# A change to a kernel

A Trainium2 kernel in raw Bass. Each change is traced through the code before it is run; then its result is given, and at the end why.

## The inputs

From the reference program:

~~~python
kernel_name = 'mk_flamingo_gated_d1_seqx_r4_95759a'
_drawn_inputs = setup_inputs
def setup_inputs(seed: int=0):
    np.random.seed(seed)
    _w = jnp.asarray
    def _rec_inputs():
        import jax
        import jax.numpy as jnp
        _rk = jax.random.key(seed)
        x = 7.22e-05 + 1 * jax.random.normal(jax.random.fold_in(_rk, 1), (16, 128, 512), jnp.float32)
        _lenS = 128 - jax.random.randint(jax.random.fold_in(_rk, 7), (16,), 0, max(1, 128 // 4) + 1, jnp.int32)
        _lenS2 = 128 - jax.random.randint(jax.random.fold_in(_rk, 8), (16,), 0, max(1, 128 // 4) + 1, jnp.int32)
        _ctx_2048P = jax.random.normal(jax.random.fold_in(_rk, 11), (16, 16, 512), jnp.float32)
        _ctx_2048c = jax.random.dirichlet(jax.random.fold_in(_rk, 511), 0.3 * jnp.ones((16,), jnp.float32), (16, 128))
        _ctx_2048t = jnp.einsum('bsk,bkd->bsd', _ctx_2048c, _ctx_2048P)
        _ctx_2048t = _ctx_2048t * jax.lax.rsqrt(jnp.mean(jnp.square(_ctx_2048t)) + 1e-12) * 0.953939
        ctx_2048 = 4.13588e-05 + 0.999923 * (_ctx_2048t + 0.3 * jax.random.normal(jax.random.fold_in(_rk, 611), (16, 128, 512), jnp.float32))
        _g = jax.random.normal(jax.random.fold_in(_rk, 9001), (2, 1), jnp.float32)
        _g = jnp.sign(_g) * jnp.maximum(jnp.abs(_g), 1.0) + (_g == 0) * 1.0
        g_xattn = _g[0]
        g_ffn = _g[1]
        return (x, ctx_2048, g_xattn, g_ffn)
    x, ctx_2048, g_xattn, g_ffn = _rec_inputs()
    def _L0_xattn_setup():
        import jax, jax.numpy as jnp
        import numpy as np
        N_HEAD = 8
        key = jax.random.key(seed)
        k1, k2, k3 = jax.random.split(key, 3)
        b, d, m = (4, 256, 512)
        c, n = (256, 512)
        q = jax.random.normal(k1, (b, d, m), dtype=jnp.float32)
        k = jax.random.normal(k2, (d // d * b, d, n), dtype=jnp.float32).reshape(b, d, n)
        v = jax.random.normal(k3, (b, c, n), dtype=jnp.float32)
        return {'q': q, 'k': k, 'v': v}
    _L0_xattn_all = _L0_xattn_setup()
    _L0_xattn_in = {k: v for k, v in _L0_xattn_all.items() if k in ()}
    del _L0_xattn_all
    def _L0_ffn_setup():
        import jax, jax.numpy as jnp
        import numpy as np
        B, S, H, E = (4, 512, 512, 8)
        key = jax.random.key(seed)
        k_x, k_wg, k_w, k_b = jax.random.split(key, 4)
        x = jax.random.normal(k_x, (B, S, H), dtype=jnp.float32)
        wg = jax.random.normal(k_wg, (H, E), dtype=jnp.float32) * (1.0 / np.sqrt(H))
        W = jax.random.normal(k_w, (E, H, H), dtype=jnp.float32) * (1.0 / np.sqrt(H))
        b = jax.random.normal(k_b, (E, H), dtype=jnp.float32) * 0.01
        return {'x': x, 'wg': wg, 'W': W, 'b': b}
    _L0_ffn_all = _L0_ffn_setup()
    _L0_ffn_in = {k: v for k, v in _L0_ffn_all.items() if k in ('wg', 'W', 'b')}
    del _L0_ffn_all
    return {'x': x, 'ctx_2048': ctx_2048, 'g_xattn': g_xattn, 'g_ffn': g_ffn, 'L0_ffn_wg': _L0_ffn_in['wg'], 'L0_ffn_W': _L0_ffn_in['W'], 'L0_ffn_b': _L0_ffn_in['b']}
def setup_inputs(seed=0):
    import zlib
    import numpy as np
    out = dict(_drawn_inputs(seed))
    spreads = {}
    factors = {'L0_ffn_b': 8.0}
    for name, (base, spread) in spreads.items():
        noise = np.random.default_rng([zlib.crc32(name.encode()), seed]).standard_normal(out[name].shape)
        drawn = base * np.exp(spread * noise) if base else spread * noise
        out[name] = jnp.asarray(drawn.astype(out[name].dtype))
    for name, factor in factors.items():
        out[name] = (out[name] * factor).astype(out[name].dtype)
    return out
~~~

## The kernel

This version passes the check below. Parts that the changes do not touch are left out, as marked.

~~~python
import concourse.bass as bass
from concourse import mybir
from contextlib import ExitStack
F32, BF16, I32, U32 = mybir.dt.float32, mybir.dt.bfloat16, mybir.dt.int32, mybir.dt.uint32
ALU = mybir.AluOpType
ACT = mybir.ActivationFunctionType
AX = mybir.AxisListType
NB, ROWS, DM = 16, 128, 512
NH, DH = 8, 16
NG, NJ = 2, 4
NC = DM // 128
STEPS = NG * NC
# ... lines 13 to 16 left out
KS = TERMS * DH
KA = 128
EPS = 1e-5
NE = 8
NT = NB * ROWS
CAP = NT
TILE, ENTRY = 128, 32
WIDE = 16
NSLOT = NT // TILE + NE - 1
GROUPS = ((0, 8), (8, 12), (12, 14), (14, 16))
ROUTED = (9, 13, 15, None)
RANKED = (10, 14, 15, None)
def full_tiles(batches):
    return -(-(batches * ROWS - (TILE - 1) * NE) // TILE)
PHASES = ((1, 0, full_tiles(12)), (2, full_tiles(12), full_tiles(14) - full_tiles(12)),
          (3, full_tiles(14), NSLOT - full_tiles(14)))
FIRST_LATE = PHASES[2][1]
NONE = 2 * NT
REC = 2 * DM
# ... lines 36 to 42 stand in the diff
           "t30", "t31", "t32", "t33", "t40", "t41", "t42", "turn0", "t43", "t50", "t51", "t52", "t53",
           "t60", "t61", "t62", "t63", "t70", "t71", "t72", "t73", "rows")
SLOT = {e: (1, 0, 2)[n % 3] for n, e in enumerate(ENTRIES)}
NUMBER = {name: n for n, name in enumerate(e for e in ENTRIES if e[0] == "t" and e[:4] != "turn")}
def holder(name, route, rows, rows_in_last):
    here = ENTRIES[:ENTRIES.index(name)]
    for e in reversed(here):
        if SLOT[e] == SLOT[name] and (e != "route" or route) and (e != "rows" or rows):
            return e, 0
    for e in reversed(ENTRIES):
        if SLOT[e] == SLOT[name] and e != "route" and (e != "rows" or rows_in_last):
            return e, RING_BATCH
def phase_of(s):
    return next(n for n, (_, first, slots) in enumerate(PHASES) if first <= s < first + slots)
class Batch:
    def __init__(self, i, p):
        self.i, self.p = i + p // 2, p % 2
        self.b = self.i * 2 + self.p
    def known(self, b):
        return isinstance(self.b, int) and self.b == b
    def plus(self, n):
        return Batch(self.i, self.p + n) if n >= 0 else Batch(self.i - 1, self.p + n + 2)
# ... lines 65 to 67 left out
    def add(self, op):
        op.then_inc(self.sem, 1)
        self.n += 1
    def settle(self):
        self.eng.wait_ge(self.sem, self.base + self.n)
def wait(eng, sem, value):
    if not isinstance(value, int) or value > 0:
        eng.wait_ge(sem, value)
def stand_alone(eng):
    eng.nop(nofuse=True)
# ... lines 78 to 83 left out
def build(nc, x_rows, x_perm, k_perm, v_t, w_t, wg_t, bias, g_attn, g_ffn, out):
    ctx = ExitStack()
    with ctx:
        def sb(name, shape, dt=F32):
            return ctx.enter_context(nc.sbuf_tensor(name, shape, dt))
        def sem(name):
            return ctx.enter_context(nc.semaphore(name))
        parts_dram = nc.dram_tensor("parts_dram", [NB, 2, NP, ROWS, DM], BF16, kind="Internal").ap()
        recs_dram = nc.dram_tensor("recs_dram", [NT, REC], F32, kind="Internal").ap()
        table_dram = nc.dram_tensor("table_dram", [NE * CAP, WIDE], I32, kind="Internal").ap()
# ... lines 94 to 96 left out
        earlier = sb("earlier", [128, 128], BF16)
# ... lines 98 to 106 left out
        minus = sb("minus", [128, 1])
# ... lines 108 to 112 left out
        none_i = sb("none_i", [128, 256], I32)
        wg_sb = sb("wg_sb", [128, NC, NE])
        w_sb = sb("w_sb", [128, NC, NE, DM])
# ... lines 116 to 181 left out
        ps_scores = ctx.enter_context(nc.psum_tensor("ps_scores", [128, 2, 2, DM], F32))
        ps_ring = ctx.enter_context(nc.psum_tensor("ps_ring", [128, 3, DM], F32))
# ... lines 184 to 187 left out
        table_set = sem("table_set")
# ... lines 189 to 192 left out
        w_loaded = sem("w_loaded")
# ... lines 194 to 198 left out
        pool_const = sem("pool_const")
# ... lines 200 to 211 left out
        ranks_full, ranks_taken = sem("ranks_full"), sem("ranks_taken")
        shift_ready = sem("shift_ready")
        scores_ready, exp_done, pv_done = sem("scores_ready"), sem("exp_done"), sem("pv_done")
        low_read, high_read = sem("low_read"), sem("high_read")
        low_turned, high_turned = sem("low_turned"), sem("high_turned")
        inverted, spread = sem("inverted"), sem("spread")
        recip_ready, x1_done = sem("recip_ready"), sem("x1_done")
# ... lines 219 to 230 left out
        rec_in = [sem(f"rec_in{r}") for r in range(NREC)]
        f_xt_full, f_xt_ready = sem("f_xt_full"), sem("f_xt_ready")
        y_full, y_ready = sem("y_full"), sem("y_ready")
        y_stored = [sem(f"y_stored{r}") for r in range(NREC)]
# ... lines 235 to 237 left out
        POOL_CONSTS = 15
        block = ctx.enter_context(nc.Block())
        rows_bank, route_bank, last_bank = ps_ring[:, SLOT["rows"]], ps_ring[:, SLOT["route"]], ps_ring[:, 1]
        def turned_bank(s):
            return ps_xt[:, s % 2] if s > 0 else ps_ring[:, 0]
# ... lines 243 to 259 left out
        def _(sp):
            def load_rows_keys(B):
                wait(sp, rest_ready, B.b * 2)
                if not isinstance(B.b, int):
                    stand_alone(sp)
                sp.dma_start(xp_in[:], x_perm[bass.ds(B.b, 1)].rearrange("o p m -> (o p) m")).then_inc(xk_in, 16)
                sp.dma_start(k_in[:], k_perm[bass.ds(B.b, 1)].rearrange("o p m -> (o p) m")).then_inc(xk_in, 16)
            def load_values(B):
                wait(sp, v_ready, B.b)
                if not isinstance(B.b, int):
                    stand_alone(sp)
                sp.dma_start(v_in[:].rearrange("p c g j d -> p (c g j d)"),
                             v_t[bass.ds(B.b, 1)].rearrange("o p m -> (o p) m")).then_inc(v_loaded, 16)
            def load_residual(B):
                wait(sp, low_added if not B.known(NB - 1) else x1_done, B.b)
                if not isinstance(B.b, int):
                    stand_alone(sp)
                sp.dma_start(x_in[:], x_rows[bass.ds(B.b, 1)].rearrange("o p m -> (o p) m")).then_inc(x_loaded, 16)
# ... lines 278 to 287 left out
            def load_stack(B, g):
                wait(sp, parts_out, B.b * 16)
                if not isinstance(B.b, int):
                    stand_alone(sp)
                wait(sp, scores_ready, B.b * (2 * STEPS) + (STEPS * (g + 1) - 4 * STEPS))
                if not isinstance(B.b, int):
                    stand_alone(sp)
# ... lines 295 to 299 left out
            def store_recips(B, g):
                wait(sp, recips_in[g], B.b * (16 * NJ))
                if not isinstance(B.b, int):
                    stand_alone(sp)
                sp.wait_ge(sums_inverted[g], B.b + 1)
                stand_alone(sp)
                sp.dma_start(recip_dram[g].rearrange("j (t c) -> (j t) c", c=DM // 32), sums[:, g]).then_inc(recips_out[g], 16)
            def spread_recips(B, g):
                wait(sp, (low_added, x1_done)[g], B.b)
                if not isinstance(B.b, int):
                    stand_alone(sp)
                sp.wait_ge(recips_out[g], B.b * 16 + 16)
                stand_alone(sp)
                for j in range(NJ):
                    at = 32 * j + g * DH
                    sp.dma_start(scale[at:at + DH, g], recip_dram[g, j].partition_broadcast(DH)).then_inc(recips_in[g], 16)
            def load_shift(B, g):
                sp.wait_ge(shift_ready, B.b * 2 + (g + 1))
                if not isinstance(B.b, int):
                    stand_alone(sp)
# ... lines 320 to 330 stand in the diff
                sp.dma_start(recs_dram[bass.ds(B.b * ROWS, ROWS)], rec[:, B.p]).then_inc(rec_out[B.p], 16)
            load_rows_keys(Batch(0, 0))
            sp.dma_start(gates[:, 0:1], g_attn.partition_broadcast(128)).then_inc(consts_in, 16)
# ... lines 334 to 350 left out
            for g in range(NG):
                load_stack(Batch(0, 1), g)
            load_values(Batch(0, 1))
# ... lines 354 to 375 stand in the diff
                if B.known(0):
                    sp.wait_ge(dve_const, DVE_CONSTS)
                if not isinstance(B.b, int) or B.b + 2 < NB:
                    load_stack(B.plus(2), 0)
                if not B.known(NB - 1):
                    load_shift(B.plus(1), 0)
                if not isinstance(B.b, int) or B.b + 4 < NB:
                    load_rows_keys(B.plus(4))
# ... lines 384 to 391 stand in the diff
                        for s in range(2):
# ... lines 393 to 402 stand in the diff
            for r in range(NREC):
                sp.wait_ge(y_stored[r], 16 * len(range(r, NSLOT, NREC)))
        @block.gpsimd
        def _(pool):
            chain = Chain(pool, pool_chain)
            steps = [lambda: nc.gpsimd.memset(identity[:], 0.0),
# ... lines 409 to 415 left out
                     lambda: nc.gpsimd.memset(minus[:], -1.0),
                     lambda: nc.gpsimd.iota(none_i[:], [[0, 256]], base=NONE, channel_multiplier=0),
# ... lines 418 to 423 left out
                     lambda: nc.gpsimd.iota(entries[:].rearrange("p b o -> p (b o)"), [[0, NB * WIDE]], base=0,
                                            channel_multiplier=0),
                     lambda: nc.gpsimd.iota(entries[:, :, 0], [[ROWS, NB]], base=0, channel_multiplier=1),
                     lambda: nc.gpsimd.iota(slot_tokens[:].rearrange("p q o -> p (q o)"), [[0, ENTRY * WIDE]], base=NONE,
# ... lines 428 to 430 left out
            assert len(steps) == POOL_CONSTS
            for n, step in enumerate(steps):
                step().then_inc(pool_const, 1)
                pool.wait_ge(pool_const, n + 1)
            def rstd(B, stats, mv, rs, done, scale):
                pool.wait_ge(stats, B.b + 1)
                stand_alone(pool)
                chain.add(nc.gpsimd.tensor_scalar(rs[:, 0:1], mv[:, 1:2], EPS, scale, ALU.add, ALU.mult))
# ... lines 439 to 447 stand in the diff
            def rstd2(B):
                wait(pool, xn2_ready, B.b)
                rstd(B, ln2_stats, mv2, rs2, ln2_rstd, 1.0)
            def copy_values(B):
                pool.wait_ge(v_loaded, B.b * 16 + 16)
                wait(pool, pv_done, (B.b - 1) * STEPS)
                stand_alone(pool)
                chain.add(nc.gpsimd.tensor_copy(v_ones[:, B.p, :, 0, :, 0:DH], v_in[:, :, 0]))
                nc.gpsimd.tensor_copy(v_ones[:, B.p, :, 1, :, DH:2 * DH], v_in[:, :, 1]).then_inc(v_ready, 1)
            def rests(B):
                for n, (s, src) in enumerate(((1, k_in), (0, qn))):
                    pool.wait_ge(high_cast, B.b * 2 + (n + 1))
                    wait(pool, low_ready, B.b * 2)
                    nc.gpsimd.tensor_tensor(resid[:, s], src[:], parts[:, s, 0], ALU.subtract).then_inc(rest_ready, 1)
            def lows(B):
# ... lines 463 to 466 left out
                pool.dma_start(parts_dram[bass.ds(B.b, 1)].rearrange("o s t p m -> p (o s t) m"),
                               parts[:].rearrange("p s t m -> p (s t) m")).then_inc(parts_out, 16)
            def add_low(B):
                pool.wait_ge(low_read, B.b + 1)
                stand_alone(pool)
                pool.wait_ge(recips_in[0], B.b * (16 * NJ) + 16 * NJ)
                stand_alone(pool)
                wait(pool, rec_out[B.p], B.i * 16)
                if not isinstance(B.b, int):
                    stand_alone(pool)
                chain.add(nc.gpsimd.tensor_tensor(rec[:, B.p, DM:2 * DM], low_num[:], scale[:, 0], ALU.mult))
# ... lines 478 to 481 left out
            def add_high(B):
                pool.wait_ge(high_read, B.b + 1)
# ... lines 484 to 523 left out
            def spread_sums(B, g):
                pool.wait_ge(inverted, (B.b - TURNED) * 2 + (g + 1))
                if g == 0:
                    wait(pool, recip_ready, B.b - TURNED)
                to = 0 if g == 0 else DH
                nc.gpsimd.tensor_copy(recip_turned[:].rearrange("p (t c) -> p t c", c=32)[:, :, to:to + DH],
                                      recip[:, g].unsqueeze(2).to_broadcast([128, DM // 32, DH])).then_inc(spread, 1)
            def read_slots(phase):
                if phase > 0:
                    pool.wait_ge(cols_ready, phase)
                    chain.add(nc.gpsimd.iota(slot_tokens[:, :, 0], [[0, ENTRY]], base=NONE, channel_multiplier=0))
                    chain.settle()
                pool.wait_ge(slots_ready, phase + 1)
                pool.wait_ge(table_out, 16 * GROUPS[PHASES[phase][0]][1])
                pool.indirect_dma_start(slot_tokens[:].rearrange("p q o -> p (q o)"), None, table_blocks,
                                        bass.IndirectOffsetOnAxis(ap=slot_block[:, 0:1], axis=0),
                                        bounds_check=NE * CAP // ENTRY - 1, oob_is_err=False).then_inc(tokens_in, 16)
# ... lines 541 to 543 left out
            def gather(s):
                phase, r = phase_of(s), s % NREC
                wait(pool, y_ready, s - (NREC - 1))
                group, first, _ = PHASES[phase]
# ... lines 548 to 551 left out
            def scatter(s):
                phase, r = phase_of(s), s % NREC
                col = s - PHASES[phase][1]
                pool.wait_ge(y_ready, s + 1)
                pool.indirect_dma_start(out, bass.IndirectOffsetOnAxis(ap=token_cols[:, phase, col:col + 1], axis=0),
                                        y_out[r], None,
                                        bounds_check=NT - 1, oob_is_err=False).then_inc(y_stored[r], 16)
# ... lines 559 to 573 left out
            def end(B):
# ... lines 575 to 577 left out
                read_slots(0)
# ... lines 579 to 581 left out
                for s in range(NREC):
                    gather(s)
                number_places(2)
# ... lines 585 to 591 stand in the diff
                split_maxima(B, 1)
                load_shift(B, 1)
                if prep:
                    rstd1(B.plus(3))
                if B.known(RANKED[1]):
# ... lines 597 to 610 left out
                if B.known(RANKED[0]):
                    pool.wait_ge(table_set, 16)
                    number_places(0)
                if isinstance(B.b, int) and RANKED[0] <= B.b < RANKED[0] + 3:
                    first = 3 * (B.b - RANKED[0])
                    store_tokens(first, min(first + 3, GROUPS[0][1]))
                if not by_transfer(B):
                    spread_sums(B, 0)
# ... lines 619 to 628 stand in the diff
                if s + NREC == FIRST_LATE:
# ... lines 630 to 640 stand in the diff
                act.wait_ge(ln1_rstd, B.b + 1)
                wait(act, rest_ready, B.b * 2)
                nc.scalar.activation(qn[:], xp_in[:], ACT.Identity, bias=rs1[:, 2:3], scale=rs1[:, 1:2]).then_inc(qn_ready, 1)
            def norm2(B):
                act.wait_ge(ln2_rstd, B.b + 1)
                nc.scalar.activation(rec[:, B.p, 0:DM], rec[:, B.p, DM:2 * DM], ACT.Identity, bias=rs2[:, 2:3],
                                     scale=rs2[:, 1:2]).then_inc(xn2_ready, 1)
# ... lines 648 to 650 left out
            def cast_high(B, s):
                src, ready, value = ((qn, qn_ready, B.b + 1), (k_in, xk_in, B.b * 32 + 32))[s]
                act.wait_ge(ready, value)
                wait(act, parts_out, B.b * 16 - 16)
                if B.known(1):
# ... lines 656 to 661 left out
            def read_low(B):
                act.wait_ge(pv_done, B.b * STEPS + NC)
                wait(act, low_added, B.b)
# ... lines 665 to 670 stand in the diff
                first, end = GROUPS[group]
                act.wait_ge(top_ready, group + 1)
                nc.scalar.activation(gate_exp[:, first:end], below_top[:, first:end], ACT.Exp).then_inc(gate_summed, 1)
            def evacuate(s, bank):
                act.wait_ge(f_xt_full, s + 1)
                wait(act, y_full, s - 1)
                nc.scalar.copy(f_xt[:, s % 2].rearrange("p c n -> p (c n)"), bank).then_inc(f_xt_ready, 1)
            def take_maxima(B, g):
                act.wait_ge(turned_full, turned(B, g))
                stand_alone(act)
                wait(act, shift_in[g], B.b * 48)
                if not isinstance(B.b, int):
                    stand_alone(act)
                nc.scalar.copy(shift[:, g], ps_ring[0:NJ * NC, SLOT[("turn0", "turn1")[g]], 0:128]).then_inc(turned_taken, 1)
            def take_low_sums(B):
                act.wait_ge(low_read, B.b + 1)
                stand_alone(act)
                act.dma_start(sums[:, 0], low_num[DH:128:32].rearrange("j (t c) -> j t c", c=DM // 32)).then_inc(sums_in[0], 16)
            def take_high_sums(B, rows):
                if 0 in rows:
                    act.wait_ge(high_read, B.b + 1)
                    stand_alone(act)
# ... lines 693 to 695 left out
            def exps(B, k, between=None):
                for jp in range(2):
                    if jp == 1 and between:
                        between()
                    act.wait_ge(scores_ready, B.b * (2 * STEPS) + (2 * k + jp + 1))
                    if jp == 0:
                        wait(act, pv_done, B.b * STEPS + (k - 1))
# ... lines 703 to 717 left out
            def emit(B, prev, prev2, nxt, prep):
                end = B.known(NB - 1)
                for k in range(STEPS):
# ... lines 721 to 747 left out
                    for group in range(2):
                        if k == 2 and B.known(ROUTED[group]):
# ... lines 750 to 752 left out
                    if k == 5 and end:
                        norm2(B.plus(-1))
                    if k == 7 and prev:
                        take_rows(B.plus(-1))
            rounds(act, emit)
# ... lines 758 to 767 stand in the diff
        def _(dve):
            chain = Chain(dve, dve_chain)
            first_steps = [lambda: nc.vector.memset(stacks[KS:KA, 0].rearrange("p s g j m -> p (s g j m)"), 0.0)]
            steps = [lambda: nc.vector.memset(low_half[:], 0.0)]
            steps += [lambda j=j: nc.vector.memset(low_half[32 * j:32 * j + DH], 1.0) for j in range(NJ)]
            steps += [lambda: nc.vector.tensor_scalar(high_half[:], low_half[:], -1.0, 1.0, ALU.mult, ALU.add),
# ... lines 774 to 778 left out
            steps += [lambda: nc.vector.tensor_scalar(low_gate[:], low_half[:], gates[:, 2:3], None, ALU.mult),
                      lambda: nc.vector.tensor_scalar(high_gate[:], high_half[:], gates[:, 2:3], None, ALU.mult),
# ... lines 781 to 786 left out
            def set_constants(steps, first):
                for n, step in enumerate(steps):
                    step().then_inc(dve_const, 1)
                    dve.wait_ge(dve_const, first + n + 1)
            def maximum(base, k, c):
# ... lines 792 to 794 left out
                nc.vector.tensor_reduce(neg_max[:, g, j, c:c + 1], ps_ring[:, SLOT[tile]], AX.X, ALU.max,
                                        negate=True).then_inc(ring_free, 1)
            def take_first_maxima():
                dve.wait_ge(turned_full, 1)
                nc.vector.tensor_copy(shift[:, 0], ps_ring[0:NJ * NC, 0, 0:128]).then_inc(turned_taken, 1)
# ... lines 800 to 802 left out
            def mean1(B):
                chain.settle()
                stand_alone(dve)
                nc.vector.bn_aggr(mv1[:], st1[:]).then_inc(ln1_stats, 1)
            def read_last_low(B):
                dve.wait_ge(pv_done, B.b * STEPS + NC)
                dve.wait_ge(x1_done, B.b)
                nc.vector.tensor_scalar(low_num[:], ps_pv[:], low_only[:], None, ALU.mult).then_inc(low_read, 1)
            def invert_taken(B, g):
                of = 16 * (1, NJ)[g]
# ... lines 813 to 819 stand in the diff
            def invert_sums(B, g):
                dve.wait_ge((low_turned, high_turned)[g], B.b - TURNED + 1)
                wait(dve, spread, (B.b - TURNED) * 2 + (g - 1))
                at = DH if g == 0 else 0
                nc.vector.reciprocal(recip[:, g], den_turned[:, g].rearrange("p (t c) -> p t c", c=32)[:, :, at]
                                     ).then_inc(inverted, 1)
            def turn_back(B):
                dve.wait_ge(spread, (B.b - TURNED) * 2 + 2)
                wait(dve, x1_done, B.b)
# ... lines 829 to 832 left out
            def mean2(B):
                chain.settle()
                stand_alone(dve)
                nc.vector.bn_aggr(mv2[:], st2[:]).then_inc(ln2_stats, 1)
            def take_logits(B):
                dve.wait_ge(logits_full, B.b + 1)
                for group in range(2):
                    if B.known(RANKED[group] - 2):
                        dve.wait_ge(ranks_full, group + 1)
                nc.vector.tensor_copy(logits[:, bass.ds(B.b, 1)].rearrange("p o e -> p (o e)"),
                                      route_bank[:, 0:NE]).then_inc(logits_taken, 1)
            def wide(ap, n, e):
                return ap.unsqueeze(2).to_broadcast([128, n, e])
            def each(ap, n):
                return ap.unsqueeze(1).to_broadcast([128, n, NE])
            def find_experts(group):
                first, end = GROUPS[group]
# ... lines 850 to 863 left out
            def take_ranks(group, bank):
                first, end = GROUPS[group]
# ... lines 866 to 870 left out
                nc.vector.tensor_tensor(count[:], count[:], bank[:, n * NE:(n + 1) * NE], ALU.add).then_inc(ranks_taken, 1)
            def find_places(group):
                of = slice(*GROUPS[group])
                dve.wait_ge(ranks_taken, group + 1)
# ... lines 875 to 877 left out
            def find_gates(group):
# ... lines 879 to 884 left out
                nc.vector.tensor_scalar(entries[:, of, 1].bitcast(F32), gate_inv[:, of], gates[:, 3:4], None,
                                        ALU.mult).then_inc(gates_found, 1)
# ... lines 887 to 904 left out
            def find_blocks(phase):
# ... lines 906 to 917 left out
                wait(dve, tokens_in, 16 * phase)
                nc.vector.scalar_tensor_tensor(slot_block[:], slot_f[:, 1:2], float(TILE // ENTRY), part[:], ALU.mult,
                                               ALU.add).then_inc(slots_ready, 1)
            def name_experts(phase):
                chain.add(nc.vector.reduce_sum(slot_f[:, 0:1], passed[:], AX.X))
                chain.settle()
                chain.add(nc.vector.tensor_scalar(expert_wide[:], slot_f[:, 0:1].to_broadcast([128, 32]), float(NE - 1),
                                                  None, ALU.min))
                chain.settle()
                chain.add(nc.vector.transpose(expert_cols[:], expert_wide[:]))
                chain.settle()
                nc.vector.tensor_copy(slot_expert[:, phase], expert_cols[:]).then_inc(expert_ready, 1)
            def take_tiles(phase):
                chain.add(nc.vector.tensor_tensor(skip[:], tiles[:], ends[:], ALU.subtract))
                chain.settle()
                chain.add(nc.vector.tensor_scalar(skip[:], skip[:], float(PHASES[phase][2]), 0.0, ALU.add, ALU.max))
                chain.settle()
                chain.add(nc.vector.tensor_tensor(skip[:], skip[:], tiles[:], ALU.min))
                chain.settle()
                chain.add(nc.vector.tensor_tensor(taken[:, 0:NE], taken[:, 0:NE], skip[:], ALU.add))
                chain.settle()
            def take_columns(phase):
                dve.wait_ge(tokens_in, 16 * (phase + 1))
                chain.add(nc.vector.transpose(token_cols[:, phase], slot_tokens[:, :, 0]))
                chain.settle()
                nc.vector.transpose(gate_cols[:, phase], slot_tokens[:, :, 1].bitcast(F32)).then_inc(cols_ready, 1)
            def add_bias(s):
                phase, r = phase_of(s), s % NREC
                col = s - PHASES[phase][1]
                if col == 0:
                    dve.wait_ge(expert_ready, phase + 1)
                if s == 0:
                    dve.wait_ge(bias_in, 16 * 4)
                e = nc.vector.value_load(slot_expert[0:1, phase, col:col + 1], min_val=0, max_val=NE - 1)
                dve.wait_ge(rec_in[r], 16 * (s // NREC + 1))
                chain.add(nc.vector.scalar_tensor_tensor(
                    recs_in[r][:, DM:2 * DM], biases.rearrange("p (e n) -> p e n", e=NE)[:, bass.ds(e, 1)]
                    .rearrange("p o n -> p (o n)"), gate_cols[:, phase, col:col + 1], recs_in[r][:, DM:2 * DM],
                    ALU.mult, ALU.add))
            def combine(s, bank):
# ... lines 958 to 961 left out
                wait(dve, y_stored[r], s // NREC * 16)
                nc.vector.scalar_tensor_tensor(y_out[r], bank, gate_cols[:, phase, col:col + 1],
                                               recs_in[r][:, DM:2 * DM], ALU.mult, ALU.add).then_inc(y_ready, 1)
# ... lines 965 to 983 left out
            dve.wait_ge(pool_const, POOL_CONSTS)
# ... lines 985 to 995 left out
            def add_attention(B):
                dve.wait_ge(high_read, B.b + 1)
                chain.add(nc.vector.tensor_tensor(num[:], low_num[:], high_num[:], ALU.add))
                chain.settle()
                dve.wait_ge(recip_ready, B.b - TURNED + 1)
                dve.wait_ge(x_loaded, B.b * 16 + 16)
                dve.wait_ge(rec_out[B.p], B.i * 16)
                chain.add(nc.vector.tensor_tensor(num[:], num[:], den[:], ALU.mult))
# ... lines 1004 to 1007 left out
            def end(B):
# ... lines 1009 to 1012 left out
                take_logits(B.plus(-2))
# ... lines 1014 to 1016 left out
                take_columns(0)
                take_ranks(2, ps_ring[:, 0, RANK_AT:])
# ... lines 1019 to 1021 left out
                take_tiles(0)
                count_tiles(1)
                read_last_low(B)
# ... lines 1025 to 1032 stand in the diff
                base = ring_base(B)
                for k in range(STEPS):
                    for c in range(NC):
                        at = k, c
                        maximum(base, k, c)
                        if prep and at == (0, 3):
                            stats1(B.plus(3))
                        if prev2 and at == (0, 3):
                            take_logits(B.plus(-2))
                        for group in range(2):
                            if B.known(RANKED[group]) and at == (0, 3):
                                take_ranks(group, route_bank[:, RANK_AT:])
                        if prep and at == (0, 3):
                            mean1(B.plus(3))
                        if prev:
                            attended = B.plus(-1)
                            if at == (2, 0):
                                invert_taken(attended, 1)
                            if at == (5, 2):
                                stats2(attended)
                            if at == (5, 3):
                                mean2(attended)
                        if by_transfer(B):
                            if at == (6, 3):
                                invert_taken(B, 0)
                        else:
                            if at == (4, 3):
                                turn_sums(B, 0)
                            if at == (7, 1):
                                invert_sums(B, 0)
                        for group in range(2):
                            if B.known(ROUTED[group]) and at == (1, 1):
                                find_experts(group)
                            if B.known(RANKED[group]) and at == (1, 1):
                                find_places(group)
                            if B.known(RANKED[group]) and at == (1, 3):
                                find_gates(group)
            rounds(dve, emit, lambda: (chain, chain.n, DVE_BATCH))
# ... lines 1071 to 1097 stand in the diff
                held, ago = holder(name, prev2, prev, prev2)
                if held == "rows":
                    pe.wait_ge(rows_taken, B.b - 1)
                elif held == "route":
                    pe.wait_ge(logits_taken, B.b - 1)
                    for group in range(2):
                        if B.known(RANKED[group]):
                            pe.wait_ge(ranks_taken, group + 1)
                elif held == "turn1":
                    wait(pe, turned_taken, turned(B.plus(-1) if ago else B, 1))
                elif held == "turn0":
                    wait(pe, turned_taken, turned(B if ago else B.plus(1), 0))
                else:
                    wait(pe, ring_free, ring_base(B) + (NUMBER[held] + 1 - ago))
            def scores_for_max(B, prev, prev2, k, chunks):
# ... lines 1113 to 1116 left out
                for c in chunks:
                    tile = f"t{k}{c}"
                    take_slot(B, tile, prev, prev2)
                    nc.tensor.matmul(ps_ring[:, SLOT[tile]], q_stack[0:KS, into.p, g, j, c * 128:(c + 1) * 128],
                                     k_stack[0:KS, into.p, g, j], start=True, stop=True).then_inc(ring_full, 1)
            def turn_maxima(g, slot):
                nc.tensor.transpose(ps_ring[0:NJ * NC, slot, 0:128], neg_max[:, g].rearrange("p j c -> p (j c)"),
                                    identity[:]).then_inc(turned_full, 1)
            def scores(B, k, jp):
# ... lines 1126 to 1132 left out
                wait(pe, exp_done, B.b * (2 * STEPS) + (2 * k + jp - 1))
                for j in (2 * jp, 2 * jp + 1):
                    last = nc.tensor.matmul(ps_scores[:, jp, j % 2], k_stack[0:KA, B.p, g, j, c * 128:(c + 1) * 128],
                                            q_stack[0:KA, B.p, g, j], start=True, stop=True)
                last.then_inc(scores_ready, 1)
            def values(B, k):
                g, c = divmod(k, NC)
                pe.wait_ge(exp_done, B.b * (2 * STEPS) + (2 * k + 2))
                if k == 0:
                    pe.wait_ge(v_ready, B.b + 1)
                if c == 0:
                    if g == 0:
                        wait(pe, high_read, B.b)
                        if B.known(NB - 1):
                            pe.wait_ge(high_turned, B.b - TURNED)
                    elif B.known(NB - 1):
                        pe.wait_ge(turned_taken, turned(B, 1))
                    else:
                        pe.wait_ge(low_read, B.b + 1)
                        if not by_transfer(B):
                            pe.wait_ge(low_turned, B.b - TURNED + 1)
                into = last_bank if B.known(NB - 1) and g == 1 else ps_pv
                for j in range(NJ):
                    last = nc.tensor.matmul(into[32 * j:32 * j + 32], v_ones[:, B.p, c, g, j], probs[:, k % 2, j],
                                            start=c == 0, stop=c == NC - 1)
                last.then_inc(pv_done, 1)
            def turn_rows(B):
                pe.wait_ge(xn2_ready, B.b + 1)
                if isinstance(B.b, int) and B.b > RANKED[1] - 1:
                    pe.wait_ge(logits_taken, B.b)
                for c in range(NC):
                    last = nc.tensor.transpose(rows_bank[:, c * 128:(c + 1) * 128], rec[:, B.p, c * 128:(c + 1) * 128],
                                               identity[:])
                last.then_inc(rows_full, 1)
            def route(B):
                pe.wait_ge(rows_taken, B.b + 1)
                if isinstance(B.b, int) and B.b > RANKED[1] - 2:
                    pe.wait_ge(logits_taken, B.b)
                for c in range(NC):
                    last = nc.tensor.matmul(route_bank[:, 0:NE], xt[:, c], wg_sb[:, c], start=c == 0, stop=c == NC - 1)
                last.then_inc(logits_full, 1)
            def rank(group, bank):
                first, end = GROUPS[group]
                n = end - first
                pe.wait_ge(onehot_ready, group + 1)
                wait(pe, ranks_taken, group)
                for b in range(n):
                    nc.tensor.matmul(bank[:, n * NE:(n + 1) * NE], ones_bf[:], onehot[:, first + b], start=b == 0,
                                     stop=b == n - 1)
                nc.tensor.matmul(bank[:, 0:n * NE], earlier[:], onehot[:, first:end].rearrange("p b e -> p (b e)"),
                                 start=True, stop=False)
                for b in range(n - 1):
                    last = nc.tensor.matmul(bank[:, (b + 1) * NE:n * NE].rearrange("p (b e) -> p b e", e=NE), ones_bf[:],
                                            onehot[:, first + b:first + b + 1].to_broadcast([128, n - 1 - b, NE]),
                                            start=False, stop=b == n - 2)
                last.then_inc(ranks_full, 1)
            def turn_slot(s, bank):
                pe.wait_ge(rec_in[s % NREC], 16 * (s // NREC + 1))
                for c in range(NC):
# ... lines 1192 to 1198 stand in the diff
                if col == 0:
                    pe.wait_ge(expert_ready, phase + 1)
                e = nc.tensor.value_load(slot_expert[0:1, phase, col:col + 1], min_val=0, max_val=NE - 1)
# ... lines 1202 to 1209 stand in the diff
                last.then_inc(y_full, 1)
            pe.wait_ge(pool_const, POOL_CONSTS)
            pe.wait_ge(dve_const, STACK_CONSTS)
            pe.wait_ge(consts_in, 16 * 3)
            for n in range(START_PAIRS):
# ... lines 1215 to 1218 left out
                wait(pe, start_free, n - 1)
                for c in (2 * h, 2 * h + 1):
                    last = nc.tensor.matmul(ps_scores[:, n % 2, c % 2], q_stack[0:KS, 0, g, j, c * 128:(c + 1) * 128],
                                            k_stack[0:KS, 0, g, j], start=True, stop=True)
                last.then_inc(start_full, 1)
# ... lines 1224 to 1226 left out
            def emit(B, prev, prev2, nxt, prep):
                for k in range(STEPS):
# ... lines 1229 to 1232 left out
                    if k == 1 and not nxt:
                        route(B.plus(-2))
                    if nxt:
                        scores_for_max(B, prev, prev2, k, (1, 2))
                    if k == 0:
                        if B.known(0):
                            pe.wait_ge(start_free, START_PAIRS)
                        wait(pe, ring_free, ring_base(B) + (NUMBER["t00"] + 1 if nxt else 0))
# ... lines 1241 to 1246 left out
                    elif prev:
                        values(B.plus(-1), STEPS - 1)
                    if k == 3 and B.known(RANKED[2]):
                        pe.wait_ge(ring_free, ring_base(B))
                        rank(2, ps_ring[:, 0, RANK_AT:])
                    if nxt:
                        scores_for_max(B, prev, prev2, k, (3,))
                    if k == 7 and prev:
# ... lines 1255 to 1263 stand in the diff
                        for group in range(2):
                            if B.known(RANKED[group]):
                                rank(group, route_bank[:, RANK_AT:])
            pe.wait_ge(dve_const, DVE_CONSTS)
# ... lines 1268 to 1293 stand in the diff
    from concourse import mybir as mb
    from concourse.bass_utils import run_bass_kernel_spmd as run
    x = np.ascontiguousarray(x)
# ... lines 1297 to 1299 left out
    arrays = {
# ... lines 1301 to 1304 left out
        "w_t": np.asarray(L0_ffn_W).transpose(2, 0, 1).reshape(NC, 128, NE * DM).transpose(1, 0, 2)
# ... lines 1306 to 1319 left out
~~~

## The check

Each version is built for the chip and then run in the instruction-level simulator with its race detector on. The run must end, and the outputs must be finite and agree with the reference within bounds. A version can fail by a data race, a semaphore race, a deadlock, NaN or inf, wrong values, a read of memory that it has not written, or a refusal by the build. The simulator fills memory that was never written with NaN and refuses most reads of bytes that still belong to an earlier tile.

## Change 1, to the kernel above

~~~diff
--- before.py
+++ after.py
@@ -36,7 +36,7 @@
 NREC = 4
 MAGIC = 1.5 * 2.0 ** 23
 RING_BATCH = 32
-DVE_BATCH, POOL_BATCH = 2, 15
+DVE_BATCH, POOL_BATCH = 2, 13
 TURNED = 14
 RANK_AT = 64
 ENTRIES = ("t00", "t01", "t02", "turn1", "t03", "route", "t10", "t11", "t12", "t13", "t20", "t21", "t22", "t23",
@@ -320,11 +320,14 @@
                 for t in range(NP):
                     sp.dma_start(q_stack[KS + t:KS + t + 1, B.p, g].rearrange("o j (c m) -> o (j c) m", c=NC),
                                  shift_parts[:, g, t]).then_inc(shift_in[g], 16)
-            def load_weights(first, pieces):
+            def load_weight(B):
                 n = NC * NE * DM // NB
-                for piece in range(first, first + pieces):
-                    sp.dma_start(w_sb[:].rearrange("p c e n -> p (c e n)")[:, piece * n:(piece + 1) * n], w_t[piece]
-                                 ).then_inc(w_loaded, 16)
+                sp.dma_start(w_sb[:].rearrange("p c e n -> p (c e n)")[:, bass.ds(B.b * n, n)],
+                             w_t[bass.ds(B.b, 1)].rearrange("o p n -> (o p) n")).then_inc(w_loaded, 16)
+            def clear_table():
+                sp.wait_ge(pool_const, POOL_CONSTS)
+                sp.dma_start(table_dram.rearrange("(k h p) o -> k h (p o)", h=WIDE // 2, p=256 // WIDE),
+                             none_i[:].unsqueeze(1).to_broadcast([128, WIDE // 2, 256])).then_inc(table_set, 16)
             def store_record(B):
                 sp.wait_ge(xn2_ready, B.b + 1)
                 stand_alone(sp)
@@ -354,22 +357,19 @@
             sp.wait_ge(pads_in, 16)
             load_shift(Batch(0, 0), 0)
             load_rows_keys(Batch(1, 1))
+            clear_table()
+            load_weight(Batch(0, 0))
             def emit(B, prev, prev2, nxt, prep):
                 if prev and nxt:
                     load_stack(B.plus(1), 1)
                 if prev and by_transfer(B.plus(-1)):
                     store_recips(B.plus(-1), 1)
+                    load_weight(B)
                     spread_recips(B.plus(-1), 1)
+                elif B.known(NB - 1):
+                    load_weight(B)
                 if prev and nxt:
                     load_values(B.plus(1))
-                if B.known(NB - 4):
-                    load_weights(0, 2)
-                if B.known(NB - 3):
-                    load_weights(2, 2)
-                if B.known(NB - 2):
-                    load_weights(6, 4)
-                if B.known(NB - 1):
-                    load_weights(10, 6)
                 if prev2:
                     store_record(B.plus(-2))
                 load_residual(B)
@@ -384,8 +384,6 @@
                 if by_transfer(B):
                     store_recips(B, 0)
                     spread_recips(B, 0)
-                if B.known(NB - 3):
-                    load_weights(4, 2)
                 if B.known(NB - 2):
                     for g in range(NG):
                         sp.wait_ge(scores_ready, B.b * (2 * STEPS) + STEPS * (g + 1))
@@ -393,10 +391,6 @@
                             at = (s * NG + g) * 2 * DM
                             sp.dma_start(biases[:, at:at + 2 * DM], bias[at:at + 2 * DM].partition_broadcast(128)
                                          ).then_inc(bias_in, 16)
-                if B.known(1):
-                    sp.wait_ge(pool_const, POOL_CONSTS)
-                    sp.dma_start(table_dram.rearrange("(k h p) o -> k h (p o)", h=WIDE // 2, p=256 // WIDE),
-                                 none_i[:].unsqueeze(1).to_broadcast([128, WIDE // 2, 256])).then_inc(table_set, 16)
             rounds(sp, emit)
             store_record(Batch(7, 0))
             store_record(Batch(7, 1))
@@ -439,9 +433,8 @@
                 chain.settle()
                 chain.add(nc.gpsimd.tensor_tensor(rs[:, 1:2], rs[:, 0:1], power[:], ALU.pow))
                 chain.settle()
-                chain.add(nc.gpsimd.tensor_tensor(rs[:, 0:1], rs[:, 1:2], mv[:, 0:1], ALU.mult))
-                chain.settle()
-                nc.gpsimd.tensor_tensor(rs[:, 2:3], rs[:, 0:1], minus[:], ALU.mult).then_inc(done, 1)
+                stand_alone(pool)
+                nc.gpsimd.tensor_scalar(rs[:, 2:3], rs[:, 1:2], mv[:, 0:1], -1.0, ALU.mult, ALU.mult).then_inc(done, 1)
             def rstd1(B):
                 wait(pool, qn_ready, B.b)
                 rstd(B, ln1_stats, mv1, rs1, ln1_rstd, float(DH))
@@ -585,7 +578,6 @@
                 store_tokens(*GROUPS[2])
                 spread_sums(B, 0)
                 spread_sums(B, 1)
-                read_slots(1)
             def emit(B, prev, prev2, nxt, prep):
                 if B.known(NB - 1):
                     return end(B)
@@ -619,10 +611,14 @@
             rounds(pool, emit, lambda: (chain, chain.n, POOL_BATCH))
             last = Batch(7, 1)
             rstd2(last)
+            read_slots(1)
             for s in range(NSLOT):
+                first = s + NREC in (PHASES[1][1], FIRST_LATE)
                 if s == 2:
                     number_places(3)
                     store_tokens(*GROUPS[3])
+                if first:
+                    scatter(s)
                 if s + NREC == PHASES[1][1]:
                     pool.wait_ge(cols_ready, 2)
                     records_stored(GROUPS[2][1])
@@ -630,11 +626,11 @@
                     pool.wait_ge(cols_ready, 3)
                     records_stored(NB)
                 if s + NREC < NSLOT:
-                    wait(pool, y_ready, s + 1)
                     gather(s + NREC)
+                if not first:
+                    scatter(s)
                 if s == 2:
                     read_slots(2)
-                scatter(s)
         @block.scalar
         def _(act):
             def norm1(B):
@@ -665,6 +661,8 @@
                 nc.scalar.mul(low_num[:], ps_pv[:], (low_gate if by_transfer(B) else low_only)[:]).then_inc(low_read, 1)
             def read_high(B):
                 act.wait_ge(pv_done, B.b * STEPS + STEPS)
+                if B.known(NB - 1):
+                    act.wait_ge(high_turned, NB - TURNED)
                 wait(act, x1_done, B.b)
                 nc.scalar.mul(high_num[:], last_bank if B.known(NB - 1) else ps_pv[:], (high_gate if by_transfer(B) else high_only)[:]).then_inc(high_read, 1)
             def exp_gates(group):
@@ -758,10 +756,10 @@
             for s in range(NSLOT):
                 if s == 1:
                     read_high(Batch(7, 1))
+                if s == 2:
+                    norm2(Batch(7, 1))
                 if s == 3:
-                    norm2(Batch(7, 1))
                     take_rows(Batch(7, 1))
-                if s == 4:
                     exp_gates(3)
                 evacuate(s, turned_bank(s))
         @block.vector
@@ -813,7 +811,10 @@
                 dve.wait_ge(sums_in[g], B.b * of + of)
                 nc.vector.reciprocal(sums[:, g], sums[:, g]).then_inc(sums_inverted[g], 1)
             def turn_sums(B, g):
-                dve.wait_ge((low_read, high_read)[g], B.b + 1)
+                if B.known(NB - 1) and g == 1:
+                    dve.wait_ge(pv_done, NB * STEPS)
+                else:
+                    dve.wait_ge((low_read, high_read)[g], B.b + 1)
                 if B.known(TURNED):
                     dve.wait_ge((low_added, x1_done)[g], TURNED)
                 nc.vector.transpose(den_turned[:, g], last_bank if B.known(NB - 1) and g == 1 else ps_pv[:]).then_inc((low_turned, high_turned)[g], 1)
@@ -1025,8 +1026,6 @@
                 turn_sums(B, 0)
                 find_blocks(1)
                 invert_sums(B, 0)
-                name_experts(1)
-                take_tiles(1)
             def emit(B, prev, prev2, nxt, prep):
                 if B.known(NB - 1):
                     return end(B)
@@ -1071,27 +1070,31 @@
             last = Batch(7, 1)
             turn_sums(last, 1)
             invert_sums(last, 1)
+            add_bias(0)
+            take_logits(last.plus(-1))
             turn_back(last)
             add_attention(last)
-            take_logits(last.plus(-1))
-            take_columns(1)
-            add_bias(0)
             for s in range(NSLOT):
                 if s == 2:
                     take_logits(last)
                     find_experts(3)
                     find_gates(3)
+                    take_columns(1)
                     take_ranks(3, ps_ring[:, 0, RANK_AT:])
                     find_places(3)
+                    add_bias(2)
+                if s == 3:
                     count_tiles(2)
                     find_blocks(2)
-                if s == 3:
                     name_experts(2)
                 if s == 4:
                     take_columns(2)
                 combine(s, ps_y[:, s % 2])
-                if s + 1 < NSLOT:
+                if s + 1 < NSLOT and s != 1:
                     add_bias(s + 1)
+                if s == 0:
+                    name_experts(1)
+                    take_tiles(1)
         @block.tensor
         def _(pe):
             def take_slot(B, name, prev, prev2):
@@ -1192,7 +1195,7 @@
                     last = nc.tensor.transpose(bank[:, c * 128:(c + 1) * 128], recs_in[s % NREC][:, c * 128:(c + 1) * 128],
                                                identity[:])
                 last.then_inc(f_xt_full, 1)
-            def expert(s, between=None, at=2):
+            def expert(s, between):
                 phase = phase_of(s)
                 col = s - PHASES[phase][1]
                 bank = ps_y[:, s % 2]
@@ -1202,8 +1205,8 @@
                 wait(pe, y_ready, s - 1)
                 pe.wait_ge(f_xt_ready, s + 1)
                 for c in range(NC):
-                    if c == at and between:
-                        between()
+                    if c in between:
+                        between[c]()
                     last = nc.tensor.matmul(bank, f_xt[:, s % 2, c],
                                             w_sb[:, c, bass.ds(e, 1)].rearrange("p o n -> p (o n)"),
                                             start=c == 0, stop=c == NC - 1)
@@ -1255,9 +1258,6 @@
                         if nxt:
                             take_slot(B, "rows", prev, prev2)
                         turn_rows(B.plus(-1))
-                    if k == 7 and B.known(NB - 1):
-                        pe.wait_ge(ranks_taken, 3)
-                        turn_slot(0, turned_bank(0))
                     if k == 0 and prev2 and nxt:
                         take_slot(B, "route", prev, prev2)
                         route(B.plus(-2))
@@ -1268,26 +1268,25 @@
             rounds(pe, emit)
             last = Batch(7, 1)
             values(last, STEPS - 1)
+            pe.wait_ge(ranks_taken, 3)
+            turn_slot(0, turned_bank(0))
+            route(last.plus(-1))
             pe.wait_ge(w_loaded, 16 * NB)
-            turn_slot(1, turned_bank(1))
             def turn_next(s):
-                wait(pe, f_xt_ready, s)
-                turn_slot(s + 1, turned_bank(s + 1))
+                if s + 1 < NSLOT:
+                    wait(pe, f_xt_ready, s)
+                    turn_slot(s + 1, turned_bank(s + 1))
+            def rank_and_turn(s):
+                rank(3, ps_ring[:, 0, RANK_AT:])
+                turn_next(s)
             for s in range(NSLOT):
                 if s == 1:
-                    route(last.plus(-1))
-                if 0 < s and s + 1 < NSLOT and s + 1 != FIRST_LATE:
-                    turn_next(s)
-                if s == 2:
+                    expert(s, {2: lambda: turn_next(1), 3: lambda: turn_rows(last)})
+                elif s == 2:
                     route(last)
-                if s == 1:
-                    expert(s, lambda: turn_rows(last), 3)
-                elif s == 2:
-                    expert(s, lambda: rank(3, ps_ring[:, 0, RANK_AT:]))
-                elif s + 1 == FIRST_LATE:
-                    expert(s, lambda: turn_next(FIRST_LATE - 1))
+                    expert(s, {2: lambda: rank_and_turn(2)})
                 else:
-                    expert(s)
+                    expert(s, {2: lambda: turn_next(s)})
 def kernel(x, ctx_2048, g_xattn, g_ffn, L0_ffn_wg, L0_ffn_W, L0_ffn_b):
     import numpy as np
     import concourse.bacc as bacc
~~~

### Trace

1. Hunks in order.
- `POOL_BATCH` 15 to 13: the gpsimd chain count per loop trip.
- SP: `load_weights(first, pieces)` becomes `load_weight(B)`, one piece of `w_sb` by `bass.ds(B.b * n, n)`; `clear_table` moves from batch 1 to before the rounds (`none_i`, `table_dram`, `table_set`); weight loads move to each batch.
- Pool `rstd`: two tensor_tensor ops become one `tensor_scalar` into `rs[:, 2:3]`, with one `chain.add` fewer.
- Pool tail: `read_slots(1)` moves from `end` to after `rstd2(last)`; `scatter` and `gather` are reordered and a wait on `y_ready` goes.
- ACT: `read_high` waits `high_turned` for batch 15; `norm2` at s=2, `exp_gates(3)` at s=3.
- DVE: `turn_sums(15, 1)` waits `pv_done`; the tail is reordered.
- PE: `turn_slot(0)`, `route`, `turn_next` and `rank` are reordered; `expert` takes a dict.

2. Pool chain count. The old `rstd` held adds at the first tensor_scalar, the pow and the mult: three. The new one holds two. A batch calls `rstd1` and `rstd2`, so two adds fall away: 15 - 2 = 13. `minus` is no longer read here, and its memset stays, so `POOL_CONSTS = 15` still fits. The count closes.

3. The new `tensor_scalar(rs[:, 2:3], rs[:, 1:2], mv[:, 0:1], -1.0, mult, mult)`: the pow that writes `rs[:, 1:2]` is followed by `chain.settle()`. `mv` was written before `stats`, which was awaited at the top. A pointer scalar beside an immediate is an ordinary form. `stand_alone(pool)` only adds a nop. The value is -(rstd·mean), as before. For the WAR on `mv`, `done` still follows the last read. Closed.

4. Weight coverage. Is each of 16 pieces loaded once? `load_weight(Batch(0,0))` gives piece 0. In emit, `prev and by_transfer(B-1)` loads piece B; `elif B.known(15)` loads 15. `TURNED = 14` and `invert_sums` counts from B.b - TURNED, so batches 0..13 go by transfer. B=1..14 load pieces 1..14, and B=15 has B-1=14 not by transfer, so the elif loads 15. Total 16, and `pe.wait_ge(w_loaded, 16 * NB)` wants 256. Each waits for all, so shared increments are harmless.
Shape: n = 4·8·512/16 = 1024, and the old slice of `w_t[piece]` was [128, n]; `w_t[bass.ds(B.b,1)].rearrange("o p n -> (o p) n")` is the same. In the loop `B.b` is an expression and `B.b * n` is one too, as used by `recs_dram[bass.ds(B.b * ROWS, ROWS)]`. A dynamic slice on an SBUF free dim also appears in `logits[:, bass.ds(B.b, 1)]`, on an engine. Is it legal for a DMA? The start address is register-held and element steps stay in one row. The Trainium skill states no bar on that. Closed.

5. Does `w_sb` share bytes with something earlier? `w_sb = sb("w_sb", ...)` is its own tensor, but lines 116 to 181 are left out and `biases` and `recs_in` are views somewhere. `biases.rearrange` and `recs_in[r]` are used without `[:]`, so they are views; the base waits on `scores_ready` for stacks before loading `biases`, which points at `k_stack` or `q_stack`. `y_out[r]` is a view as well. The old weight loads ran from batch 12 with no wait of their own, so no reuse of `w_sb` as early storage is guarded there; whether a view of `w_sb` exists before that is unseen. The batch-12 loads in the old order would have needed some order if one did. No printed line aliases it.

6. `clear_table`: `pool_const >= 15` covers `none_i`. `table_set` is awaited by `by RANKED[0]`: `pool.wait_ge(table_set, 16)`. Moved before the loop; one issue; count 16. Closed.

7. `read_slots(1)` moved. It waits `cols_ready >= 1`, clears `slot_tokens[:, :, 0]`, then `slots_ready >= 2` and `table_out`. DVE `take_columns(0)` in `end` gives `cols_ready` 1. `find_blocks(1)` in DVE `end` increments `slots_ready` to 2, with `tokens_in` 16 awaited. Before it on pool: `rstd2(last)` waits `ln2_stats` from `add_attention(last)`. So gather 0..3 are issued earlier in `end`, with nothing that waits on phase 1. DVE reaches `add_attention` after `add_bias(0)` and `take_logits(14)`.

8. Deadlock trial before slot 0. DVE: `turn_sums(last,1)` waits `pv_done = 16*8 = 128`, met by PE `values(last, 7)`. `high_turned` then is 2 (14 and 15), and ACT `read_high` waits `high_turned >= 2`. But ACT issues `read_high` at s=1, after `evacuate(0)`, which waits `f_xt_full >= 1`: PE `turn_slot(0)` waits `rec_in[0]` and `ranks_taken >= 3`. `ranks_taken` 3 is from DVE `take_ranks(2)` in `end`, earlier. `rec_in[0]` is from pool gather 0. Fine.
DVE `add_bias(0)` waits `expert_ready 1`, `bias_in`, `rec_in[0]`: all from earlier work. `take_logits(14)` waits `logits_full >= 15`: PE `route(last-1)` follows `turn_slot(0)` and waits `rows_taken >= 15`. ACT takes rows of 14 where? `take_rows(B.plus(-1))` at k=7 of batch 15, in emit. `logits_taken >= 14` for route(14): DVE `take_logits(13)` in `end`. Fine.
DVE `turn_back(15)` waits `spread >= 4`: pool `spread_sums(15, 1)` in `end` waits `inverted`, given by `invert_sums(last, 1)`. Pool `end` comes before `rstd2`. In pool `end` is there still anything needing later DVE? gather(0..3) come in `end` before `spread_sums`, needing columns 0. Fine. `add_attention` waits `high_read 16`: ACT at s=1. Fine.

9. Main tail, s=0: PE `expert(0, {2: turn_next(0)})`. `wait(pe, f_xt_ready, 0)` is void; `turn_slot(1)` goes to `turned_bank(1) = ps_xt[:,1]`. No conflict with slot 0. `expert(0)` writes `ps_y[:,0]`. DVE `combine(0)`, `add_bias(1)`, then `name_experts(1)` and `take_tiles(1)`. `expert_ready` 2 is needed first at col 0 of phase 1.

10. Phases: full_tiles(b) = ceil((128b - 1016)/128). b=12: 520/128 gives 5. b=14: 776/128 gives 7. NSLOT = 16+7 = 23. PHASES first 0,5,7; `FIRST_LATE = 7`. Gather first of phase 1: s+4=5, s=1. First late: s+4=7, s=3. `first` is true at s=1 and s=3.

11. Pool at s=0: gather(4), whose `wait(pool, y_ready, s-(NREC-1))` = 4-3 = 1, which replaces the deleted `y_ready >= s+1`. So `recs_in[0]` is reused after combine 0. Then scatter(0) waits 1. s=1: scatter(1) waits `y_ready 2`, then `cols_ready 2`, gather(5) with `y_ready >= 2`. s=2: `number_places(3)`, `store_tokens`, gather(6), scatter(2), `read_slots(2)`. `cols_ready` 2 comes from DVE `take_columns(1)`, at s=2, after `take_logits(last)`, `find_experts(3)`, `find_gates(3)`. s=3: scatter(3), `cols_ready 3`, gather(7).

12. Pool s=1 waits `cols_ready 2`, so DVE must reach it with no pool step beyond. `take_logits(15)` waits `logits_full 16`: PE `route(last)` at s=2, waiting `rows_taken >= 16` and `logits_taken >= 15`. `rows_taken 16` is ACT `take_rows(15)`, at s=3 before `exp_gates` and `evacuate(3)`, after `evacuate(2)`. `evacuate(2)` waits `f_xt_full 3` from `turn_slot(2)`, called within expert(1) at c=2, before `turn_rows(last)` at c=3. `evacuate(2)` also waits `y_full >= 1`. So ACT evacuates 2, then `take_rows(15)` waits `rows_full 16`. PE `turn_rows(last)` waits `xn2_ready 16`: ACT `norm2(15)` at s=2, waiting `ln2_rstd 16` from pool `rstd2(last)`, before `read_slots(1)`. `turn_next(1)` waits `f_xt_ready >= 1` and `rec_in[2]`. Fine. No cycle.

13. DVE `find_gates(3)` needs ACT `exp_gates(3)` at s=3, after `take_rows(15)`, before `evacuate(3)`; its `top_ready 4` comes from `find_experts(3)`. Met. `take_columns(1)` waits `tokens_in 32`, from `read_slots(1)` with phase 1, issued before the loop. It needed `slots_ready 2` and `table_out` for groups through 14 batches, stored by `store_tokens(*GROUPS[2])` in `end`. Met. `take_ranks(3)` waits PE `rank(3)` at expert(2) c=2, on `onehot_ready 4`. PE expert(2) first waits `f_xt_ready 3` from `evacuate(2)`: met. `add_bias(2)` waits `rec_in[2]`, gathered in `end`; combine(2) waits `y_full 3`. Skipping `add_bias(2)` at s=1 is matched by s=2. Pool `number_places(3)` at s=2 follows scatter(1) and gather(5), whose `cols_ready 2` is met before `find_places(3)`. Met.

14. After `rank(3)`, `turn_next(2)` waits `f_xt_ready 2` and `rec_in[3]`, from `end`. ACT `evacuate(3)` comes after `exp_gates(3)`: met. DVE s=3: `find_blocks(2)` waits `tokens_in 32`: met; `slots_ready 3`, pool `read_slots(2)` clears `slot_tokens` after `cols_ready 2`. DVE s=4: `take_columns(2)` waits `tokens_in 48`. Pool scatter(2) before it needs `y_ready 3`: met.
At expert(4): `expert_ready 2` is only for slot 5. PE expert(3) c=2: `turn_slot(4)` needs `rec_in[0]` 32, gather(4) at pool s=0: met. expert(4): `turn_slot(5)` needs gather(5): pool s=1. expert(5): `turn_slot(6)`, gather(6) at pool s=2: met. expert(6): `turn_slot(7)`, gather(7) at s=3 after `cols_ready 3`, from DVE s=4: met.
DVE s=5's `add_bias(6)` and s=6's `add_bias(7)` need the same gathers. The phase 1 columns at `add_bias(5)`, after combine(4), follow `take_columns(1)` at s=2.

15. `name_experts(1)` before `take_tiles(1)`: both read `passed`, `ends`, left by `count_tiles(1)` in `end`; nothing between (find_experts, find_blocks(2) come later) reuses them by visible line. `count_tiles(2)` at s=3 follows `take_tiles(1)`. Its input `count` follows `take_ranks(3)`. Closed.

16. PSUM banks. `turn_slot(0)` uses `ps_ring[:,0]` after `ranks_taken 3`. `SLOT`: index%3 gives (1,0,2). "route" is index 5, slot 2; "rows" is the last entry. ENTRIES up to t23: 14; t30..t33, t40, t41, t42, turn0, t43: 23; t50..t73: 35; rows index 35, 35%3=2, slot 2. `last_bank` is slot 1. `route(14)` writes bank 2; rows of 14 were taken (`rows_taken 15`). `turn_rows(15)` in bank 2: waits `logits_taken >= 15`. `rank(3)` in `ps_ring[:,0]`: slot 0 evacuated before, ordered by `expert(0)`'s `f_xt_ready 1`. ACT `read_high` versus DVE transpose on bank 1: now serialised by `high_turned`. Formerly the DVE waited `high_read`; the reverse order holds. `high_turned` counts 14 then 15, `NB - TURNED = 2`. `den_turned` and `recip` are ordered as before. `ps_y` and `ps_xt` may alias `ps_pv` or `ps_scores`: total is 8 banks (4 + 3 + `ps_pv` 1), so they are `ps_scores` halves. `turn_slot(1)` and expert(0) follow `values(last,7)`, which waited `exp_done 256`, so scores are read. `ps_y` reuse waits `y_ready s-1`; `ps_xt` reuse for `turn_slot(s+1)` waits `f_xt_ready s`. Closed.

17. Aliased SBUF: `recs_in`, `y_out` may reuse stack, `probs` or `num` storage. Gathers in `end` are unchanged. `add_bias(0)` now runs before `turn_back`/`add_attention`; it writes `recs_in[0]`, already filled by the gather. `combine` writes `y_out[0]` after `add_attention` as before. Scatter-after-gather order is guarded by `y_ready`, and `y_stored[r]` is awaited at `s // NREC * 16`: at combine(5), `y_stored[1] >= 16`, scatter(1). Combine(4) needs scatter(0). Combine(6) needs scatter(2), combine(7) scatter(3) before gather(7). Met.

18. Records: gather(5) reads `recs_dram` through `records_stored(14)`, gather(7) through `records_stored(NB)`; both still precede. SP `store_record(Batch(7,0/1))` wait `xn2_ready`, then done. `norm2` earlier helps. WAR on `rs1`: `rstd1` waits `qn_ready`. Closed.

19. No fault was met. The riskiest new access is the reversed reading of bank 1, closed by `act.wait_ge(high_turned, NB - TURNED)`; next is the weight stream, closed by 16 pieces against `16 * NB`. What remains is unseen aliasing of `w_sb`. The forecast is a pass.

Verdict before the run: it passes the check (chance of passing: 77 in 100).

### Result

The version passed the check. It also gave the right result on a Trainium2 chip.

## Why change 1 passed

A near version failed with a data race:

~~~text
PsumBankConflict: PSUM bank conflict (core 0): Activation READ(ps_ring) and the earlier DVE READ(ps_ring) both use PSUM bank 5, partitions 0-31, and nothing orders them: the earlier instruction is DVE instruction #723 and engine Activation is only synchronized with DVE instructions through #693.
Prior Instruction I-4863 : DVE StreamTranspose wait:S[pv_done]>=128 out=[dt.float32@scale_set+512:[[1024, 128], [1, 512]]] in=[dt.float32@ps_ring_set+512:[[1536, 128], [1, 512]]]  update:S[high_turned]++1
[cut]
~~~

From that version to this one:

~~~diff
--- before.py
+++ after.py
@@ -662,4 +662,6 @@
             def read_high(B):
                 act.wait_ge(pv_done, B.b * STEPS + STEPS)
+                if B.known(NB - 1):
+                    act.wait_ge(high_turned, NB - TURNED)
                 wait(act, x1_done, B.b)
                 nc.scalar.mul(high_num[:], last_bank if B.known(NB - 1) else ps_pv[:], (high_gate if by_transfer(B) else high_only)[:]).then_inc(high_read, 1)
~~~

The most exposed place is bank 1 of `ps_ring`, the `last_bank` of batch 15. Before the change, DVE's `turn_sums(last, 1)` waited `(low_read, high_read)[g]`, so it read the bank only after ACT's `read_high`. Change 1 makes DVE wait `pv_done, NB * STEPS` instead (16 · 8 = 128), the value ACT's `read_high` also waits for. Both readers then wait for the same PE matmuls; ACT's other wait, `x1_done` at 15, concerns batch 14 and does not place it after the transpose.

The order is restored the other way round. ACT now has `act.wait_ge(high_turned, NB - TURNED)`, which is 2. The transposes of batches 14 and 15 each increment `high_turned`, so ACT reads only after DVE's second one completes.

The near version lacks exactly that wait. Its message names the pair: the DVE StreamTranspose waiting `S[pv_done]>=128` and an Activation READ of `ps_ring`, both on PSUM bank 5. ACT was synchronized with DVE only through #693, while the transpose is #723.

The checker's rule comes from the message: two engines on one PSUM bank and partitions must be ordered, even read against read. The Trainium skill's PSUM page agrees, recording that such reads raise `PSUM_COLLISION` and mostly return wrong data. The near version on a chip: not run.

No cycle arises, since the DVE transpose waits only on `pv_done` and program order.

The trace in hindsight. The forecast was right. Step 16 decided it, with step 8: ACT's `high_turned` wait of 2 replaces the order that `high_read` gave.

Step 15 is false in "both read `passed`, `ends`": `name_experts` reads `passed` but not `ends`, and `take_tiles` reads `ends` and `tiles` but not `passed`. Step 1 calls `POOL_BATCH` a count per loop trip, but step 2's sum, one add fewer in each of a batch's two `rstd` calls, makes it a count per batch.

Step 5 guessed that `biases` lies in `k_stack` or `q_stack`. Step 16 took `ps_pv` as one bank and `ps_y`, `ps_xt` as `ps_scores` halves from left-out lines. Step 13's `top_ready` and step 15's claim about `count_tiles(1)` also rest on left-out lines. The pass settles the open doubt about `w_sb` for the simulator, and the chip run gave the right result.

To carry over. When a change swaps one engine's wait on another reader of a PSUM bank for a wait on the producer, check that the other reader gains a wait the opposite way, even if both only read.
